# A change to a kernel

A Trainium2 kernel in raw Bass. Each change is traced through the code before it is run; then its result is given, and at the end why.

## The inputs

From the reference program:

~~~python
kernel_name = 'mk_sandwich_d1_jaxref_r4_703b8e'
_drawn_inputs = setup_inputs
def setup_inputs(seed: int=0):
    np.random.seed(seed)
    _w = jnp.asarray
    def _L0_attn_setup():
        import jax, jax.numpy as jnp
        import numpy as np
        B, L, D_MODEL, D_STATE = (8, 1024, 256, 64)
        key = jax.random.key(seed)
        k1, k2, k3, k4 = jax.random.split(key, 4)
        u = jax.random.normal(k1, (B, L, D_MODEL), dtype=jnp.float32)
        A_log = jnp.log(jnp.arange(1, D_STATE + 1, dtype=jnp.float32))
        D = jax.random.normal(k2, (D_MODEL,), dtype=jnp.float32)
        C_re = jax.random.normal(k3, (D_MODEL, D_STATE), dtype=jnp.float32)
        C_im = jax.random.normal(k4, (D_MODEL, D_STATE), dtype=jnp.float32)
        log_dt = jnp.log(jnp.full((D_MODEL,), 0.01, dtype=jnp.float32))
        return {'u': u, 'A_log': A_log, 'D': D, 'C_re': C_re, 'C_im': C_im, 'log_dt': log_dt}
    _L0_attn_in = _L0_attn_setup()
    def _L0_ffn_setup():
        import jax, jax.numpy as jnp
        import numpy as np
        E = 8
        K = 2
        DIM = 256
        DFF = 512
        def _moe(x, Wg, bg, w1, w2):
            B, S, D = x.shape
            t = x.reshape(-1, D)
            logits = t @ Wg.T + bg
            probs = jax.nn.softmax(logits, axis=-1)
            topw, topi = jax.lax.top_k(probs, K)
            topw = topw / jnp.sum(topw, axis=-1, keepdims=True)
            combine = jnp.sum(jax.nn.one_hot(topi, E, dtype=t.dtype) * topw[..., None], axis=1)
            def body(acc, packed):
                w1e, w2e, ce = packed
                h = t @ w1e.T
                gate, up = jnp.split(h, 2, axis=-1)
                a = jax.nn.silu(gate) * up
                o = a @ w2e.T
                return (acc + ce[:, None] * o, None)
            out, _ = jax.lax.scan(body, jnp.zeros_like(t), (w1, w2, combine.T))
            return out.reshape(B, S, D)
        key = jax.random.key(seed)
        ks = jax.random.split(key, 5)
        B, S = (4, 512)
        x = jax.random.normal(ks[0], (B, S, DIM), dtype=jnp.float32)
        Wg = jax.random.normal(ks[1], (E, DIM), dtype=jnp.float32) * 0.02
        bg = jax.random.normal(ks[2], (E,), dtype=jnp.float32) * 0.02
        w1 = jax.random.normal(ks[3], (E, DFF, DIM), dtype=jnp.float32) * 0.02
        w2 = jax.random.normal(ks[4], (E, DIM, DFF // 2), dtype=jnp.float32) * 0.02
        return {'x': x, 'Wg': Wg, 'bg': bg, 'w1': w1, 'w2': w2}
    _L0_ffn_in = _L0_ffn_setup()
    _d = {'L0_attn_u': _L0_attn_in['u'], 'L0_attn_A_log': _L0_attn_in['A_log'], 'L0_attn_D': _L0_attn_in['D'], 'L0_attn_C_re': _L0_attn_in['C_re'], 'L0_attn_C_im': _L0_attn_in['C_im'], 'L0_attn_log_dt': _L0_attn_in['log_dt'], 'L0_ffn_Wg': _L0_ffn_in['Wg'], 'L0_ffn_bg': _L0_ffn_in['bg'], 'L0_ffn_w1': _L0_ffn_in['w1'], 'L0_ffn_w2': _L0_ffn_in['w2']}
    _x0 = _d['L0_attn_u']
    _d['L0_attn_u'] = jax.random.normal(jax.random.fold_in(jax.random.key(seed), 1), (8, 2048, 256), dtype=_x0.dtype)
    del _x0
    return _d
def setup_inputs(seed=0):
    import zlib
    import numpy as np
    out = dict(_drawn_inputs(seed))
    spreads = {'L0_attn_log_dt': (-4.605170249938965, 0.2)}
    factors = {}
    for name, (base, spread) in spreads.items():
        noise = np.random.default_rng([zlib.crc32(name.encode()), seed]).standard_normal(out[name].shape)
        drawn = base * np.exp(spread * noise) if base else spread * noise
        out[name] = jnp.asarray(drawn.astype(out[name].dtype))
    for name, factor in factors.items():
        out[name] = (out[name] * factor).astype(out[name].dtype)
    return out
~~~

## The kernel

This version passes the check below. Parts that the changes do not touch are left out, as marked.

~~~python
from contextlib import ExitStack
import numpy as np
import concourse.bass as bass
from concourse import mybir
F32 = mybir.dt.float32
I32 = mybir.dt.int32
ALU = mybir.AluOpType
ACT = mybir.ActivationFunctionType
AX = mybir.AxisListType
PE, SP = mybir.EngineType.PE, mybir.EngineType.SP
P = 128
B, L, C = 8, 2048, 256
NS = 64
E, K2 = 8, 2
DFF = 512
HF = DFF // 2
CH = L // P
NT = B * CH
KC = C // P
GB = 4
NG = NT // GB
PARTS = 4
GP = NG // PARTS
TP = NT // PARTS
CAPT = TP + 1
CAPR = CAPT * P
MT = TP * K2 + E
MP = MT // 2
SG = 8
NSG = C // SG
PR = SG // 2
NQ = 16
EPS = 1e-5
class Steps:
    def __init__(self, engine, sem, per, at, done=0):
        self.engine, self.sem, self.per, self.at, self.done = engine, sem, per, at, done
    def __call__(self, instruction):
        instruction.then_inc(self.sem, 1)
        self.done += 1
    def wait(self):
        self.engine.wait_ge(self.sem, self.at * self.per + self.done)
    def end(self):
        assert self.done == self.per, (self.done, self.per)
def ssm_moe_block(nc, u, A_log, D, C_re, log_dt, Wg, bg, w1, w2, out):
    ctx = ExitStack()
    with ctx:
        def sem(name):
            return ctx.enter_context(nc.semaphore(name))
        def sems(name, n=2):
            return [sem(f"{name}{i}") for i in range(n)]
        def region(name, words, dt=F32):
            return ctx.enter_context(nc.sbuf_tensor(name, [P, words], dt))
        class Carve:
            def __init__(self, base, size):
                self.base, self.size, self.at = base, size, 0
            def take(self, *shape):
                n = int(np.prod(shape))
                v = self.base[:, self.at:self.at + n]
                self.at += n
                assert self.at <= self.size, (self.at, self.size)
                names = " ".join(f"d{i}" for i in range(len(shape)))
                if len(shape) == 1:
                    return v
                return v.rearrange(f"p ({names}) -> p {names}", **{f"d{i}": s for i, s in enumerate(shape)})
            def two(self, *shape):
                return [self.take(*shape), self.take(*shape)]
        def scratch(name, shape):
            return nc.dram_tensor(name, shape, F32, kind="Internal").ap()
# ... lines 69 to 77 left out
        PSZ = C * TP
        hid = region("hid", PARTS * PSZ)
        H = hid[:, :].rearrange("p (q c t) -> p q c t", q=PARTS, c=C)
# ... lines 81 to 86 left out
        before = small.take(P)
        ones = small.take(P)
# ... lines 89 to 103 left out
        chosen, seen = [small.two(E * GB) for _ in range(2)]
# ... lines 105 to 125 left out
        zero_row = tabs.take(C)
        tile_no = tabs.take(MT)
        steps_k = tabs.take(TP)
# ... lines 129 to 173 left out
        banks = ctx.enter_context(nc.psum_tensor("banks", [P, 8 * 512], F32))
        def bank(i, n=1):
            return banks[:, 512 * i:512 * (i + n)]
# ... lines 177 to 190 left out
        rp = [bank(7)[:, 2 * GB * E + 2 * E * i:2 * GB * E + 2 * E * i + 2 * E] for i in range(2)]
        passed = sem("passed")
        const_in, const_ready, exp_ready, table_ready, ct_psum = (
            sem("const_in"), sem("const_ready"), sem("exp_ready"), sem("table_ready"), sem("ct_psum"))
        a_loaded, a_dve, a_scale, a_done = sems("a_loaded", 4), sems("a_dve", 4), sems("a_scale", 4), sems("a_done", 4)
        k_arg, k_exp, k_mm = sems("k_arg"), sems("k_exp"), sems("k_mm")
        k_row, k_tr, k_ready, t_stored = sem("k_row"), sem("k_tr"), sem("k_ready"), sem("t_stored")
        w_loaded, w_psum, w_copied, w_stored = sem("w_loaded"), sem("w_psum"), sem("w_copied"), sem("w_stored")
        s_toep, s_arg, s_exp, s_coef = sems("s_toep"), sems("s_arg"), sems("s_exp"), sems("s_coef")
        s_in, s_state, s_out, s_copied = sems("s_in"), sems("s_state"), sems("s_out"), sems("s_copied")
        weights_in, tabs_ready = sem("weights_in"), sem("tabs_ready")
        b_x, b_saved, b_pre, b_rstd, b_y = sems("b_x"), sems("b_saved"), sems("b_pre"), sems("b_rstd"), sems("b_y")
        b_dve, b_eg = sems("b_dve"), sems("b_eg")
        b_tp, b_tT, b_lt, b_rank, b_sent = sems("b_tp"), sems("b_tT"), sems("b_lt"), sem("b_rank"), sems("b_sent")
        q_dve, q_padded = sem("q_dve"), sem("q_padded")
        m_in, m_xp, m_xT, m_h, m_gate, m_a = (
            sems("m_in"), sems("m_xp"), sems("m_xT"), sems("m_h"), sems("m_gate"), sems("m_a"))
        m_ap, m_aT, m_o, m_oc, m_out = sems("m_ap"), sems("m_aT"), sems("m_o"), sems("m_oc"), sems("m_out")
        f_x, f_idx, f_got, f_dve, f_scale, f_z, f_saved = (
            sems("f_x"), sems("f_idx"), sems("f_got"), sems("f_dve"), sems("f_scale"), sems("f_z"), sems("f_saved"))
        def apart(engine):
            engine.sem_inc(passed, 1)
        CONSTS = 20
        TABLES = 6
        K_STEPS = 3
        A_DVE = 11
        B_PRE = 25
        B_DVE = 31
        Q_DVE = 22
        F_DVE = 20
        B_VAR1, B_BIAS, B_SUM = 10, 11, 15
        B_ROWS, B_LG, B_GAP, B_SEEN, B_IDX = 4, 5, 13, 19, 28
        F_SUM, F_VAR, F_BIAS = 8, 18, 19
        ROUNDS = NG // 4
        K_ROUNDS = ROUNDS // 2
        K_HALF = K_ROUNDS // 2
        GU = GP // 2
        MU = MP // 2
        SENT = 16 * K2 * GB
        CY = 8
        NCY = GP // 2
        def after(engine, sem_, value):
            if not (isinstance(value, int) and value == 0):
                engine.wait_ge(sem_, value)
        def loop(engine, count, body):
            body(0)
            with engine.Fori(0, count - 1) as i:
                body(i + 1)
        def cycles(engine, cycle, m, b, f):
            first = m == 0 or b == 0 or f == 0
            if first:
                cycle(0, m, b, f, False)
            with engine.Fori(0, NCY - 1 - first) as i:
                cycle(i + 1 if first else i, m, b, f, False)
            cycle(NCY - 1, m, b, f, True)
        def following(i, b, last):
            return (b, i + 1) if not last else (b + 1, 0) if b + 1 < PARTS else None
        class Pair:
            def __init__(self, p, i, c):
                self.p, self.s, self.u, self.j = p, c % 2, MU * p + CY // 2 * i + c // 2, CY * i + c
        block = ctx.enter_context(nc.Block())
        @block.sync
        def _(sp):
# ... lines 254 to 262 left out
            def w_load(n):
                after(sp, w_psum, n)
                for v, w in ((wrow1, w1), (wrow2, w2)):
                    sp.dma_start(v, w.rearrange("e (j p) k -> p e j k", p=P)[:, bass.ds(n, 1)].rearrange("p o j k -> p (o j) k")).then_inc(w_loaded, 16)
            def w_store(n):
                sp.wait_ge(w_copied, 2 * n + 2)
                for v, w in ((wst1, w1_dram), (wst2, w2_dram)):
                    sp.dma_start(w[:, :, bass.ds(n, 1), :].rearrange("p k o n -> p k (o n)"), v).then_inc(w_stored, 16)
            def a_round(n, first=False, last=False):
                for s in range(4):
                    after(sp, a_done[s], n)
                    sp.dma_start(slots[:, s], u_rows[:, bass.ds(4 * GB * n + GB * s, GB), :]).then_inc(a_loaded[s], 16)
                if not first:
                    w_store(n - 1)
                if not last:
                    w_load(n + 1)
# ... lines 279 to 283 left out
            w_store(ROUNDS - 1)
            def b_load(n, s):
                after(sp, b_saved[s], 16 * n)
                if not isinstance(n, int):
                    apart(sp)
                after(sp, b_dve[s], B_DVE * (n - 1) + B_ROWS if not isinstance(n, int) or n else 0)
                sp.dma_start(slots[:, s], u_rows[:, bass.ds(2 * GB * n + GB * s, GB), :]).then_inc(b_x[s], 16)
            def b_save(n, s):
                sp.wait_ge(b_pre[s], B_PRE * n + B_SUM)
                sp.dma_start(x2_rows[:, bass.ds(2 * GB * n + GB * s, GB), :], slots[:, s]).then_inc(b_saved[s], 16)
# ... lines 294 to 308 left out
            def m_load(pair, tiles):
                after(sp, m_xp[pair.s], pair.u)
                if not isinstance(pair.u, int):
                    apart(sp)
                lists = list_dram[pair.p].rearrange("(n r) c -> n r c", r=P)
                for t, at in enumerate(tiles):
                    sp.dma_start(xin[pair.s][:, t, :], lists[bass.ds(at, 1)].rearrange("o r c -> r (o c)")).then_inc(m_in[pair.s], 16)
            def two_pairs(p, i, c):
                v = nc.values_load_multi_w_load_instructions(in_tile[0:1, p, bass.ds(2 * CY * i + 2 * c, 4)], engines=(SP,),
                                                             min_val=0, max_val=E * CAPT - 1)[1]
                return {c: v[0:2], c + 1: v[2:4]}
            def m_first(p):
                sp.wait_ge(q_dve, Q_DVE * p + 2)
                sp.wait_ge(tabs_ready, 3)
                for e in range(0, E, 4):
                    ends_at = nc.values_load_multi_w_load_instructions(idx_pad[0:1, e:e + 4], engines=(SP,), min_val=0, max_val=E * CAPR - P)[1]
                    for at in ends_at:
                        sp.dma_start(list_dram[p][bass.ds(at, P), :], zero_row).then_inc(q_padded, 16)
                sp.wait_ge(q_dve, Q_DVE * (p + 1))
                sp.wait_ge(q_padded, 16 * E * (p + 1))
                for s in range(2):
                    sp.wait_ge(b_sent[s], SENT * GU * (p + 1))
                tiles = two_pairs(p, 0, 0)
                tiles.update(two_pairs(p, 0, 2))
                for c in range(4):
                    m_load(Pair(p, 0, c), tiles[c])
            def f_store(n, s):
                sp.wait_ge(f_dve[s], F_DVE * (n + 1))
                sp.dma_start(out_rows[:, bass.ds(2 * GB * n + GB * s, GB), :], fx[s]).then_inc(f_saved[s], 16)
            def f_load(n, s):
                after(sp, f_saved[s], 16 * n)
                if not isinstance(n, int):
                    apart(sp)
                sp.wait_ge(b_saved[s], 16 * (n + 1))
                sp.dma_start(fx[s], x2_rows[:, bass.ds(2 * GB * n + GB * s, GB), :]).then_inc(f_x[s], 16)
            def cycle(i, m, b, f, last):
                tiles = {}
                ahead = b is not None and following(i, b, last) is not None
                for k in range(CY):
                    if m is not None:
                        if k % 2 == 0:
                            tiles.update(two_pairs(m, i, k + 4))
                        m_load(Pair(m, i, k + 4), tiles[k + 4])
                    if ahead and k == 1:
                        for s in range(2):
                            b_load(GU * b + i + 1, s)
                    if f is not None and k == 2 and not (f == 0 and isinstance(i, int) and i == 0):
                        f_store(GU * f + i - 1, 1)
                    if f is not None and k == 3:
                        for s in range(2):
                            f_load(GU * f + i, s)
                    if ahead and k in (5, 6):
                        b_save(GU * b + i + 1, k - 5)
                    if f is not None and k == 7:
                        f_store(GU * f + i, 0)
# ... lines 364 to 374 left out
        def _(pool):
# ... lines 376 to 391 left out
            def exponents(g, s, sem_):
                pool.tensor_tensor(arg[s], wd[:, bass.ds(PR * g, PR)].unsqueeze(2).broadcast_to([P, PR, P + 1]),
                                   iota_l.unsqueeze(1).broadcast_to([P, PR, P + 1]), ALU.mult).then_inc(sem_, 1)
            def power(of, sem_):
                pool.tensor_tensor(of[2], of[0], minus_half, ALU.pow).then_inc(sem_, 1)
            def a_round(n, with_k):
                for s in range(4):
                    if with_k:
                        for d in range(2):
                            after(pool, k_exp[d], 4 * n + s)
                            exponents(8 * n + 2 * s + d, d, k_arg[d])
                    pool.wait_ge(a_dve[s], A_DVE * n + A_DVE - 1)
                    power(norm4[s], a_scale[s])
# ... lines 405 to 412 left out
            def s_exponents(n):
                for s in range(2):
                    after(pool, s_exp[s], 2 * n)
                    pool.tensor_tensor(
                        vrow[s], dt_row[:, bass.ds(2 * SG * n + SG * s, SG)].rearrange("p (q m) -> p q m", m=2).unsqueeze(3).broadcast_to([P, PR, 2, NS]),
                        a_row.unsqueeze(1).unsqueeze(1).broadcast_to([P, PR, 2, NS]), ALU.mult).then_inc(s_arg[s], 1)
                    exponents(2 * n + s, s, s_arg[s])
            loop(pool, NSG // 2, s_exponents)
            def send(n, s):
                pool.wait_ge(b_dve[s], B_DVE * n + B_IDX)
                if not isinstance(n, int):
                    apart(pool)
                for k in range(K2):
                    for t in range(GB):
                        pool.indirect_dma_start(list_dram[send.part], bass.IndirectOffsetOnAxis(idx[s][:, k, t:t + 1], 0),
                                                slots[:, 2 + s, t, :], None).then_inc(b_sent[s], 16)
            def gather(n, s):
                after(pool, f_dve[s], F_DVE * n)
                pool.wait_ge(f_idx[s], n + 1)
                if not isinstance(n, int):
                    apart(pool)
                for k in range(K2):
                    for t in range(GB):
                        pool.indirect_dma_start(gat[s][:, k, t, :], None, eo_dram[gather.part],
                                                bass.IndirectOffsetOnAxis(idx_f[s][:, k, t:t + 1], 0)).then_inc(f_got[s], 16)
            def y_power(n, s):
                pool.wait_ge(b_pre[s], B_PRE * n + B_VAR1)
                power(norm4[s], b_rstd[s])
            def x_power(n, s):
                pool.wait_ge(b_pre[s], B_PRE * n + B_PRE)
                power(norm8[s], b_rstd[s])
            def share_power(n, s):
                pool.wait_ge(b_dve[s], B_DVE * n + B_GAP)
                pool.tensor_tensor(eg[s], e_base, gap[s], ALU.pow).then_inc(b_eg[s], 1)
            def o_power(n, s):
                pool.wait_ge(f_dve[s], F_DVE * n + F_VAR)
                power(norm4[2 + s], f_scale[s])
            def cycle(i, m, b, f, last):
                ahead = b is not None and following(i, b, last) is not None
                if b is not None:
                    nb, send.part = GU * b + i, b
                    for s in range(2):
                        if ahead:
                            y_power(nb + 1, s)
                        share_power(nb, s)
                if f is not None:
                    nf, gather.part = GU * f + i, f
                    o_power(nf, 0)
                if b is not None:
                    for s in range(2):
                        send(nb, s)
                        if ahead:
                            x_power(nb + 1, s)
                if f is not None:
                    o_power(nf, 1)
                    if not last:
                        for s in range(2):
                            gather(nf + 1, s)
            def first_gather(f):
                for s in range(2):
                    pool.wait_ge(m_out[s], 16 * MU * (f + 1))
                gather.part = f
                for s in range(2):
                    gather(GU * f, s)
            for s in range(2):
                y_power(0, s)
            for s in range(2):
                x_power(0, s)
            cycles(pool, cycle, None, 0, None)
            pool.memset(zero_row, 0.0).then_inc(tabs_ready, 1)
            pool.iota(tile_no, [[1, MT]], base=0, channel_multiplier=0, allow_small_or_imprecise_dtypes=True).then_inc(tabs_ready, 1)
            pool.iota(steps_k, [[P, TP]], base=0, channel_multiplier=0, allow_small_or_imprecise_dtypes=True).then_inc(tabs_ready, 1)
            for p in range(PARTS):
                if p == 1:
                    pool.wait_ge(q_dve, Q_DVE * 2)
                if p:
                    first_gather(p - 1)
                cycles(pool, cycle, p, p + 1 if p + 1 < PARTS else None, p - 1 if p else None)
            first_gather(PARTS - 1)
            cycles(pool, cycle, None, None, PARTS - 1)
        @block.scalar
        def _(act):
# ... lines 495 to 499 left out
            def store_blocks(q):
                h, first = divmod(C // NQ * q, P)
                act.wait_ge(k_ready, K_STEPS * (h + 1))
                v = k_pad[first:first + C // NQ, h, P - 1:2 * P - 1]
                skew = bass.AP(v.tensor, v.offset, [v.ap[0], [-1, P], [1, P]])
                act.dma_start(toep_dram[C // NQ * q:C // NQ * q + C // NQ], skew).then_inc(t_stored, 16)
# ... lines 506 to 525 left out
            def s_powers(n, s):
                act.wait_ge(s_arg[s], 2 * n + 1)
                after(act, s_in[s], n)
                act.activation(e1[s].rearrange("p q (h n) -> p q h n", h=3)[:, :, 0:3:2, :], vrow[s], ACT.Exp,
                               scale=rev_pos).then_inc(s_exp[s], 1)
                act.wait_ge(s_arg[s], 2 * n + 2)
                after(act, s_coef[s], 2 * n)
                act.activation(e2[s], arg[s], ACT.Exp, scale=-1.0).then_inc(s_exp[s], 1)
            def s_copy(n, s):
                act.wait_ge(s_out[s], n + 1)
                for m in range(2):
                    last = act.activation(
                        H[:, :, bass.ds(2 * SG * n + SG * s, SG), :].rearrange("p q (c m) t -> p m c q t", m=2)[:, m],
                        yp[s][:, m].rearrange("p c (q t) -> p c q t", q=PARTS), ACT.Copy)
                last.then_inc(s_copied[s], 1)
            s_powers(0, 0)
            s_powers(0, 1)
            def s_step(n):
                for s in range(2):
                    s_powers(n + 1, s)
                    s_copy(n, s)
# ... lines 547 to 549 left out
            for s in range(2):
                act.wait_ge(s_copied[s], NSG // 2)
            def b_apply(n, s):
                act.wait_ge(b_x[s], 16 * (n + 1))
                act.wait_ge(b_pre[s], B_PRE * n + B_BIAS)
                for t in range(GB):
                    last = act.activation(slots[:, s, t, :], slots[:, s, t, :], ACT.Identity, bias=norm4[s][3][:, t:t + 1])
                last.then_inc(b_y[s], 1)
            def b_copy(n, s):
                after(act, b_lt[1 - s], n + s)
                for h in range(2):
                    act.wait_ge(b_tp[s], 2 * n + h + 1)
                    act.activation(tTs[h], tp[h], ACT.Copy).then_inc(b_tT[s], 1)
            def m_xcopy(pair):
                act.wait_ge(m_xp[pair.s], pair.u + 1)
                after(act, m_h[pair.s], pair.u)
                act.activation(xT[pair.s], px, ACT.Copy).then_inc(m_xT[pair.s], 1)
            def m_silu(pair):
                act.wait_ge(m_h[pair.s], pair.u + 1)
                after(act, m_a[pair.s], pair.u)
                act.activation(gate[pair.s], ph[pair.s][:, :, 0:HF], ACT.Silu).then_inc(m_gate[pair.s], 1)
            def m_ocopy(pair):
                act.wait_ge(m_o[pair.s], pair.u + 1)
                after(act, m_out[pair.s], 16 * pair.u)
                act.activation(o_b[pair.s], po, ACT.Copy).then_inc(m_oc[pair.s], 1)
                act.wait_ge(m_oc[pair.s], pair.u + 1)
                eouts = eo_dram[pair.p].rearrange("(j t r) c -> r j t c", t=2, r=P)
                act.dma_start(eouts[:, bass.ds(pair.j, 1)].rearrange("r o t c -> r (o t) c"), o_b[pair.s]).then_inc(m_out[pair.s], 16)
            def f_apply(n, s):
                act.wait_ge(f_dve[s], F_DVE * n + F_BIAS)
                for t in range(GB):
                    last = act.activation(gat[s][:, 1, t, :], gat[s][:, 0, t, :], ACT.Identity,
                                          scale=norm4[2 + s][2][:, t:t + 1], bias=norm4[2 + s][3][:, t:t + 1])
                last.then_inc(f_z[s], 1)
            def cycle(i, m, b, f, last):
                ahead = b is not None and following(i, b, last) is not None
                for k in range(CY):
                    if m is not None:
                        m_silu(Pair(m, i, k + 2))
                        m_xcopy(Pair(m, i, k + 4))
                        m_ocopy(Pair(m, i, k))
                    if b is not None and k in (0, 1):
                        b_copy(GU * b + i, k)
                    if ahead and k in (2, 3):
                        b_apply(GU * b + i + 1, k - 2)
                    if f is not None and k in (5, 7):
                        f_apply(GU * f + i, (k - 5) // 2)
            for s in range(2):
                b_apply(0, s)
# ... lines 599 to 622 left out
        def _(dve):
            def moments(st, tiles, s, w, of):
                for t in range(GB):
                    st(dve.bn_stats(stats[w][s][:, t, :], tiles(t)))
# ... lines 627 to 647 left out
            st.end()
            def bias(st, of):
                st(dve.tensor_tensor(of[3], of[1], of[2], ALU.mult))
            def a_round(n):
                def a_moments(s):
                    dve.wait_ge(a_loaded[s], 16 * (n + 1))
                    moments(Steps(dve, a_dve[s], A_DVE, n), lambda t: slots[:, s, t, :], s % 2, s // 2, norm4[s])
                def a_bias(s):
                    st = Steps(dve, a_dve[s], A_DVE, n, A_DVE - 1)
                    dve.wait_ge(a_scale[s], n + 1)
                    st.wait()
                    bias(st, norm4[s])
                    st.end()
# ... lines 661 to 709 left out
            def bt(v):
                return v.unsqueeze(2).broadcast_to([P, GB, E])
            def be(v):
                return v.unsqueeze(1).broadcast_to([P, GB, E])
            def scan_out(p, i, s, t):
                return H[:, p, :, bass.ds(2 * GB * i + GB * s + t, 1)].rearrange("p c o -> p (c o)")
            def b_moments(p, i, s):
                n = GU * p + i
                after(dve, b_y[s], n)
                if not isinstance(n, int):
                    apart(dve)
                st = Steps(dve, b_pre[s], B_PRE, n)
                moments(st, lambda t: scan_out(p, i, s, t), s, 0, norm4[s])
                assert st.done == B_VAR1
            def b_bias(n, s):
                st = Steps(dve, b_pre[s], B_PRE, n, B_VAR1)
                dve.wait_ge(b_rstd[s], 2 * n + 1)
                st.wait()
                bias(st, norm4[s])
                assert st.done == B_BIAS
            def b_sum(p, i, s):
                n = GU * p + i
                st = Steps(dve, b_pre[s], B_PRE, n, B_BIAS)
                x = slots[:, s]
                dve.wait_ge(b_y[s], n + 1)
                if not isinstance(n, int):
                    apart(dve)
                for t in range(GB):
                    st(dve.scalar_tensor_tensor(x[:, t, :], scan_out(p, i, s, t), norm4[s][2][:, t:t + 1], x[:, t, :], ALU.mult, ALU.add))
                assert st.done == B_SUM
                st.wait()
                moments(st, lambda t: x[:, t, :], s, 1, norm8[s])
                st.end()
            def b_rows(n, s):
                st = Steps(dve, b_dve[s], B_DVE, n)
                x, rows = slots[:, s], slots[:, 2 + s]
                after(dve, b_sent[s], SENT * n)
                dve.wait_ge(b_rstd[s], 2 * n + 2)
                dve.wait_ge(b_pre[s], B_PRE * (n + 1))
                for t in range(GB):
                    st(dve.tensor_scalar(rows[:, t, :], x[:, t, :], norm8[s][1][:, t:t + 1], norm8[s][2][:, t:t + 1], ALU.add, ALU.mult))
                assert st.done == B_ROWS
            def b_choose(n, s):
                st = Steps(dve, b_dve[s], B_DVE, n, B_ROWS)
                dve.wait_ge(b_lt[s], n + 1)
                st(dve.tensor_tensor(lg[s], lp[s], be(bg_row), ALU.add))
                st.wait()
                st(dve.tensor_reduce(best[s], lg[s], AX.X, ALU.max))
                st.wait()
                st(dve.tensor_tensor(tmp[s], lg[s], bt(best[s]), ALU.is_equal))
                st.wait()
                st(dve.tensor_tensor(tmp2[s], tmp[s], be(rev_e), ALU.mult))
                st.wait()
                st(dve.tensor_reduce(pick[s], tmp2[s], AX.X, ALU.max))
                st.wait()
                st(dve.tensor_tensor(oh1[s], be(rev_e), bt(pick[s]), ALU.is_equal))
                st.wait()
                st(dve.scalar_tensor_tensor(lg2[s], oh1[s], -1e30, lg[s], ALU.mult, ALU.add))
                st.wait()
                st(dve.tensor_reduce(best2[s], lg2[s], AX.X, ALU.max))
                st.wait()
                st(dve.tensor_tensor(gap[s], best2[s], best[s], ALU.subtract))
                assert st.done == B_GAP
                st(dve.tensor_tensor(tmp[s], lg2[s], bt(best2[s]), ALU.is_equal))
                st.wait()
                st(dve.tensor_tensor(tmp2[s], tmp[s], be(rev_e), ALU.mult))
                st.wait()
                st(dve.tensor_reduce(pick[s], tmp2[s], AX.X, ALU.max))
                st.wait()
                st(dve.tensor_tensor(oh2[s], be(rev_e), bt(pick[s]), ALU.is_equal))
                st.wait()
                by_tile = chosen[s].rearrange("p (e t) -> p t e", e=E)
                st(dve.tensor_tensor(by_tile, oh1[s], oh2[s], ALU.add))
                st.wait()
                st(dve.tensor_tensor_scan(seen[s], scan_keep, chosen[s], 0.0, ALU.mult, ALU.add))
                assert st.done == B_SEEN
            def b_places(n, s):
                st = Steps(dve, b_dve[s], B_DVE, n, B_SEEN)
                by_tile = chosen[s].rearrange("p (e t) -> p t e", e=E)
                at = 2 * GB * n + GB * s
                st.wait()
                st(dve.tensor_tensor(pos[s], seen[s].rearrange("p (e t) -> p t e", e=E), by_tile, ALU.subtract))
                dve.wait_ge(b_rank, n + 1)
                st(dve.tensor_tensor(rank_base[s], rp[s][:, 0:E], run, ALU.add))
                st.wait()
                st(dve.tensor_tensor(pos[s], pos[s], be(rank_base[s]), ALU.add))
                st(dve.tensor_tensor(run, rp[s][:, E:2 * E], run, ALU.add))
                st.wait()
                st(dve.tensor_tensor(tmp[s], oh1[s], pos[s], ALU.mult))
                st(dve.tensor_tensor(tmp2[s], oh2[s], pos[s], ALU.mult))
                st.wait()
                st(dve.tensor_reduce(slot_tab[:, 0, bass.ds(at, GB)], tmp[s], AX.X, ALU.add))
                st(dve.tensor_reduce(slot_tab[:, 1, bass.ds(at, GB)], tmp2[s], AX.X, ALU.add))
                st.wait()
                after(dve, b_sent[s], SENT * n)
                st(dve.tensor_scalar(idx[s], slot_tab[:, :, bass.ds(at, GB)], 0.0, None, ALU.add))
                assert st.done == B_IDX
            def b_shares(n, s):
                st = Steps(dve, b_dve[s], B_DVE, n, B_IDX)
                at = 2 * GB * n + GB * s
                dve.wait_ge(b_eg[s], n + 1)
                st(dve.tensor_scalar(wsum[s], eg[s], 1.0, None, ALU.add))
                st.wait()
                st(dve.reciprocal(w_tab[:, 0, bass.ds(at, GB)], wsum[s]))
                st.wait()
                st(dve.tensor_tensor(w_tab[:, 1, bass.ds(at, GB)], w_tab[:, 0, bass.ds(at, GB)], eg[s], ALU.mult))
                st.end()
                st.wait()
# ... lines 818 to 862 left out
            def m_mul(pair):
                dve.wait_ge(m_gate[pair.s], pair.u + 1)
                after(dve, m_ap[pair.s], pair.u)
                dve.tensor_tensor(act_b[pair.s], gate[pair.s], ph[pair.s][:, :, HF:DFF], ALU.mult).then_inc(m_a[pair.s], 1)
            def m_acopy(pair):
                dve.wait_ge(m_ap[pair.s], pair.u + 1)
                after(dve, m_o[pair.s], pair.u)
                dve.tensor_copy(aT[pair.s], pa).then_inc(m_aT[pair.s], 1)
            def f_places(n, s):
                after(dve, f_got[s], SENT * n)
                if not isinstance(n, int):
                    apart(dve)
                dve.tensor_copy(idx_f[s], slot_tab_i[:, :, bass.ds(2 * GB * n + GB * s, GB)]).then_inc(f_idx[s], 1)
            def f_sum(n, s):
                st = Steps(dve, f_dve[s], F_DVE, n)
                at = 2 * GB * n + GB * s
                dve.wait_ge(f_got[s], SENT * (n + 1))
                for t in range(GB):
                    st(dve.tensor_scalar(gat[s][:, 0, t, :], gat[s][:, 0, t, :], w_tab[:, 0, bass.ds(at + t, 1)], None, ALU.mult))
                st.wait()
                for t in range(GB):
                    st(dve.scalar_tensor_tensor(gat[s][:, 0, t, :], gat[s][:, 1, t, :], w_tab[:, 1, bass.ds(at + t, 1)],
                                                gat[s][:, 0, t, :], ALU.mult, ALU.add))
                assert st.done == F_SUM
            def f_moments(n, s):
                st = Steps(dve, f_dve[s], F_DVE, n, F_SUM)
                st.wait()
                moments(st, lambda t: gat[s][:, 0, t, :], s, 2, norm4[2 + s])
                assert st.done == F_VAR
            def f_bias(n, s):
                st = Steps(dve, f_dve[s], F_DVE, n, F_VAR)
                dve.wait_ge(f_scale[s], n + 1)
                st.wait()
                bias(st, norm4[2 + s])
                assert st.done == F_BIAS
            def f_add(n, s):
                st = Steps(dve, f_dve[s], F_DVE, n, F_BIAS)
                dve.wait_ge(f_x[s], 16 * (n + 1))
                dve.wait_ge(f_z[s], n + 1)
                st(dve.tensor_tensor(fx[s], fx[s], gat[s][:, 1], ALU.add))
                st.end()
            def cycle(i, m, b, f, last):
                nb = GU * b + i if b is not None else None
                nf = GU * f + i if f is not None else None
                to = following(i, b, last) if b is not None else None
                for k in range(CY):
                    if f is not None and k == 7:
                        f_bias(nf, 1)
                    if m is not None:
                        m_acopy(Pair(m, i, k + 1))
                        m_mul(Pair(m, i, k + 2))
                    if b is not None:
                        if k == 0:
                            b_rows(nb, 0)
                            b_rows(nb, 1)
                        elif k in (1, 2):
                            b_choose(nb, k - 1)
                        elif k == 3:
                            b_places(nb, 0)
                            b_places(nb, 1)
                        elif k == 4:
                            b_shares(nb, 0)
                            b_shares(nb, 1)
                    if to:
                        if k in (0, 1):
                            b_moments(*to, k)
                        elif k in (2, 3):
                            b_bias(nb + 1, k - 2)
                        elif k in (4, 5):
                            b_sum(*to, k - 4)
                    if f is not None:
                        if k == 2:
                            f_sum(nf, 0)
                        elif k == 3:
                            f_moments(nf, 0)
                        elif k == 4:
                            f_bias(nf, 0)
                        elif k == 5:
                            f_sum(nf, 1)
                            if not last:
                                f_places(nf + 1, 0)
                                f_places(nf + 1, 1)
                        elif k == 6:
                            f_moments(nf, 1)
                            f_add(nf, 0)
                        elif k == 7:
                            f_add(nf, 1)
# ... lines 950 to 957 left out
            cycles(dve, cycle, None, 0, None)
            dve.wait_ge(tabs_ready, 3)
            tile_table(0)
            for p in range(PARTS):
# ... lines 962 to 983 left out
        def _(pe):
# ... lines 985 to 990 left out
            def w_transpose(n):
                pe.wait_ge(w_loaded, 32 * (n + 1))
                after(pe, w_copied, 2 * n)
                for k in range(KC):
                    for j in range(DFF // P):
                        pe.transpose(wp1[:, k, P * j:P * j + P], wrow1[:, j, P * k:P * k + P], ident)
                    for j in range(C // P):
                        last = pe.transpose(wp2[:, k, P * j:P * j + P], wrow2[:, j, P * k:P * k + P], ident)
                last.then_inc(w_psum, 1)
# ... lines 1000 to 1021 left out
            def channel(m):
                return H[:, :, bass.ds(m, 1), :].rearrange("p q o t -> p q (o t)")
            def s_inputs(n, s):
                pe.wait_ge(s_exp[s], 2 * n + 1)
                after(pe, s_state[s], n)
                for q in range(PR):
                    for m in range(2):
                        last = pe.matmul(xp[s][:, q, :].rearrange("p (q t) -> p q t", q=PARTS), e1[s][:, q, NS * m:NS * m + P],
                                         channel(2 * SG * n + SG * s + 2 * q + m), start=(m == 0), stop=(m == 1))
                last.then_inc(s_in[s], 1)
# ... lines 1032 to 1046 left out
            def s_step(n):
                s_inputs(n, 1)
                s_outputs(n, 0)
                s_inputs(n + 1, 0)
                s_outputs(n, 1)
# ... lines 1052 to 1055 left out
            for s in range(2):
                pe.wait_ge(s_copied[s], NSG // 2)
            def b_transpose(n, s, over):
                pe.wait_ge(b_dve[s], B_DVE * n + B_ROWS)
                for h in range(2):
                    if over is None:
                        after(pe, b_tT[1 - s], 2 * (n + s))
                    else:
                        pe.wait_ge((m_xT, m_aT)[h][over[h].s], over[h].u + 1)
                    for t in range(2):
                        for k in range(KC):
                            last = pe.transpose(tp[h][:, t, k, :], slots[:, 2 + s, 2 * h + t, P * k:P * k + P], ident)
                    last.then_inc(b_tp[s], 1)
            def b_logits(n, s):
                if s == 0:
                    after(pe, b_dve[1], B_DVE * n)
                else:
                    pe.wait_ge(b_dve[0], B_DVE * n + B_LG)
                for t in range(GB):
                    if t % 2 == 0:
                        pe.wait_ge(b_tT[s], 2 * n + t // 2 + 1)
                    for k in range(KC):
                        last = pe.matmul(lp[s][:, t, :], tTs[t // 2][:, t % 2, k, :], wgT[:, k, :], start=(k == 0), stop=(k == KC - 1))
                last.then_inc(b_lt[s], 1)
            def b_ranks(n):
                for s in range(2):
                    pe.wait_ge(b_dve[s], B_DVE * n + B_SEEN)
                for s in range(2):
                    for v, w in ((before, 0), (ones, 1)):
                        last = pe.matmul(rp[s][:, E * w:E * w + E], v, seen[s].rearrange("p (e t) -> p e t", e=E)[:, :, GB - 1],
                                         start=True, stop=True)
                last.then_inc(b_rank, 1)
            def two_pairs(p, i, c):
                v = nc.values_load_multi_w_load_instructions(tile_e[0:1, p, bass.ds(2 * CY * i + 2 * c, 4)], engines=(PE,),
                                                             min_val=0, max_val=E - 1)[1]
                return {c: v[0:2], c + 1: v[2:4]}
            def m_xtr(pair):
                pe.wait_ge(m_in[pair.s], 32 * (pair.u + 1))
                after(pe, m_xT[1 - pair.s], pair.u + pair.s)
                for t in range(2):
                    for k in range(KC):
                        last = pe.transpose(px[:, t, k, :], xin[pair.s][:, t, P * k:P * k + P], ident)
                last.then_inc(m_xp[pair.s], 1)
            def m_up(pair, experts):
                pe.wait_ge(m_xT[pair.s], pair.u + 1)
                after(pe, m_a[pair.s], pair.u)
                for t, e in enumerate(experts):
                    for k in range(KC):
                        last = pe.matmul(ph[pair.s][:, t, :], xT[pair.s][:, t, k, :], W1[:, k, bass.ds(e, 1), :].rearrange("p o n -> p (o n)"),
                                         start=(k == 0), stop=(k == KC - 1))
                last.then_inc(m_h[pair.s], 1)
            def m_atr(pair):
                pe.wait_ge(m_a[pair.s], pair.u + 1)
                after(pe, m_aT[1 - pair.s], pair.u + pair.s)
                for t in range(2):
                    for k in range(KC):
                        last = pe.transpose(pa[:, t, k, :], act_b[pair.s][:, t, P * k:P * k + P], ident)
                last.then_inc(m_ap[pair.s], 1)
            def m_down(pair, experts):
                pe.wait_ge(m_aT[pair.s], pair.u + 1)
                after(pe, m_oc[1 - pair.s], pair.u + pair.s)
                for t, e in enumerate(experts):
                    for k in range(KC):
                        last = pe.matmul(po[:, t, :], aT[pair.s][:, t, k, :], W2[:, k, bass.ds(e, 1), :].rearrange("p o n -> p (o n)"),
                                         start=(k == 0), stop=(k == KC - 1))
                last.then_inc(m_o[pair.s], 1)
            def cycle(i, m, b, f, last):
                nb = GU * b + i if b is not None else None
                of = {}
                for k in range(CY):
                    if m is not None:
                        if k == 0:
                            of.update(two_pairs(m, i, 0))
                        if k % 2 == 0:
                            of.update(two_pairs(m, i, k + 2))
                        m_up(Pair(m, i, k + 2), of[k + 2])
                        if b is not None and k in (1, 2):
                            pe.wait_ge(b_tT[k - 1], 2 * nb + 2)
                        m_atr(Pair(m, i, k + 1))
                    if b is not None and k in (1, 2):
                        b_logits(nb, k - 1)
                    if m is not None:
                        m_xtr(Pair(m, i, k + 4))
                        m_down(Pair(m, i, k), of[k])
                    if b is not None and k in (0, 1):
                        b_transpose(nb, k, None if m is None else (Pair(m, i, k + 4), Pair(m, i, k + 1)))
                    if b is not None and k == 2:
                        b_ranks(nb)
            cycles(pe, cycle, None, 0, None)
            pe.wait_ge(weights_in, 32)
            pe.wait_ge(b_tT[1], 2 * GU)
            for p in range(PARTS):
                pairs = [Pair(p, 0, c) for c in range(MP)]
                if p == 0:
# ... lines 1150 to 1174 left out
_INS = ["L0_attn_u", "L0_attn_A_log", "L0_attn_D", "L0_attn_C_re", "L0_attn_log_dt",
        "L0_ffn_Wg", "L0_ffn_bg", "L0_ffn_w1", "L0_ffn_w2"]
_OUTS = [((B, L, C), "float32")]
def kernel(**inputs):
# ... lines 1179 to 1182 left out
    for name in _INS:
        a = np.ascontiguousarray(inputs[name])
        arrays[f"in_{name}_dram"] = a
        args.append(nc.dram_tensor(f"in_{name}_dram", a.shape, mybir.dt.from_np(a.dtype), kind="ExternalInput").ap())
    for i, (shape, dtype) in enumerate(_OUTS):
        args.append(nc.dram_tensor(f"out_{i}_dram", shape, mybir.dt.from_np(np.dtype(dtype)), kind="ExternalOutput").ap())
# ... lines 1189 to 1192 left out
~~~

## The check

Each version is built for the chip and then run in the instruction-level simulator with its race detector on. The run must end, and the outputs must be finite and agree with the reference within bounds. A version can fail by a data race, a semaphore race, a deadlock, NaN or inf, wrong values, a read of memory that it has not written, or a refusal by the build. The simulator fills memory that was never written with NaN and refuses most reads of bytes that still belong to an earlier tile.

## Change 1, to the kernel above

~~~diff
--- before.py
+++ after.py
@@ -201,7 +201,7 @@
         weights_in, tabs_ready = sem("weights_in"), sem("tabs_ready")
         b_x, b_saved, b_pre, b_rstd, b_y = sems("b_x"), sems("b_saved"), sems("b_pre"), sems("b_rstd"), sems("b_y")
         b_dve, b_eg = sems("b_dve"), sems("b_eg")
-        b_tp, b_tT, b_lt, b_rank, b_sent = sems("b_tp"), sems("b_tT"), sems("b_lt"), sem("b_rank"), sems("b_sent")
+        b_tp, b_tT, b_lt, b_rank, b_sent = sems("b_tp"), sems("b_tT"), sems("b_lt"), sems("b_rank"), sems("b_sent")
         q_dve, q_padded = sem("q_dve"), sem("q_padded")
         m_in, m_xp, m_xT, m_h, m_gate, m_a = (
             sems("m_in"), sems("m_xp"), sems("m_xT"), sems("m_h"), sems("m_gate"), sems("m_a"))
@@ -219,7 +219,7 @@
         Q_DVE = 22
         F_DVE = 20
         B_VAR1, B_BIAS, B_SUM = 10, 11, 15
-        B_ROWS, B_LG, B_GAP, B_SEEN, B_IDX = 4, 5, 13, 19, 28
+        B_ROWS, B_LG, B_GAP, B_SEEN, B_RUN, B_IDX = 4, 5, 13, 19, 23, 28
         F_SUM, F_VAR, F_BIAS = 8, 18, 19
         ROUNDS = NG // 4
         K_ROUNDS = ROUNDS // 2
@@ -435,6 +435,10 @@
                     for t in range(GB):
                         pool.indirect_dma_start(gat[s][:, k, t, :], None, eo_dram[gather.part],
                                                 bass.IndirectOffsetOnAxis(idx_f[s][:, k, t:t + 1], 0)).then_inc(f_got[s], 16)
+            def make_constants():
+                pool.memset(zero_row, 0.0).then_inc(tabs_ready, 1)
+                pool.iota(tile_no, [[1, MT]], base=0, channel_multiplier=0, allow_small_or_imprecise_dtypes=True).then_inc(tabs_ready, 1)
+                pool.iota(steps_k, [[P, TP]], base=0, channel_multiplier=0, allow_small_or_imprecise_dtypes=True).then_inc(tabs_ready, 1)
             def y_power(n, s):
                 pool.wait_ge(b_pre[s], B_PRE * n + B_VAR1)
                 power(norm4[s], b_rstd[s])
@@ -449,6 +453,23 @@
                 power(norm4[2 + s], f_scale[s])
             def cycle(i, m, b, f, last):
                 ahead = b is not None and following(i, b, last) is not None
+                if b == 0 and last:
+                    make_constants()
+                if m is None and b is not None:
+                    nb, send.part = GU * b + i, b
+                    for s in range(2):
+                        y_power(nb + 1, s)
+                        share_power(nb, s)
+                        send(nb, s)
+                        x_power(nb + 1, s)
+                    return
+                if m is None:
+                    nf, gather.part = GU * f + i, f
+                    for s in range(2):
+                        o_power(nf, s)
+                        if not last:
+                            gather(nf + 1, s)
+                    return
                 if b is not None:
                     nb, send.part = GU * b + i, b
                     for s in range(2):
@@ -479,9 +500,6 @@
             for s in range(2):
                 x_power(0, s)
             cycles(pool, cycle, None, 0, None)
-            pool.memset(zero_row, 0.0).then_inc(tabs_ready, 1)
-            pool.iota(tile_no, [[1, MT]], base=0, channel_multiplier=0, allow_small_or_imprecise_dtypes=True).then_inc(tabs_ready, 1)
-            pool.iota(steps_k, [[P, TP]], base=0, channel_multiplier=0, allow_small_or_imprecise_dtypes=True).then_inc(tabs_ready, 1)
             for p in range(PARTS):
                 if p == 1:
                     pool.wait_ge(q_dve, Q_DVE * 2)
@@ -789,11 +807,12 @@
                 at = 2 * GB * n + GB * s
                 st.wait()
                 st(dve.tensor_tensor(pos[s], seen[s].rearrange("p (e t) -> p t e", e=E), by_tile, ALU.subtract))
-                dve.wait_ge(b_rank, n + 1)
+                dve.wait_ge(b_rank[s], n + 1)
                 st(dve.tensor_tensor(rank_base[s], rp[s][:, 0:E], run, ALU.add))
                 st.wait()
                 st(dve.tensor_tensor(pos[s], pos[s], be(rank_base[s]), ALU.add))
                 st(dve.tensor_tensor(run, rp[s][:, E:2 * E], run, ALU.add))
+                assert st.done == B_RUN
                 st.wait()
                 st(dve.tensor_tensor(tmp[s], oh1[s], pos[s], ALU.mult))
                 st(dve.tensor_tensor(tmp2[s], oh2[s], pos[s], ALU.mult))
@@ -905,6 +924,25 @@
                 nb = GU * b + i if b is not None else None
                 nf = GU * f + i if f is not None else None
                 to = following(i, b, last) if b is not None else None
+                if m is None and b is not None:
+                    for s in range(2):
+                        b_rows(nb, s)
+                        b_moments(*to, s)
+                        b_choose(nb, s)
+                        b_places(nb, s)
+                        b_bias(nb + 1, s)
+                        b_shares(nb, s)
+                        b_sum(*to, s)
+                    return
+                if m is None:
+                    for s in range(2):
+                        f_sum(nf, s)
+                        f_moments(nf, s)
+                        if not last:
+                            f_places(nf + 1, s)
+                        f_bias(nf, s)
+                        f_add(nf, s)
+                    return
                 for k in range(CY):
                     if f is not None and k == 7:
                         f_bias(nf, 1)
@@ -1066,25 +1104,25 @@
                         for k in range(KC):
                             last = pe.transpose(tp[h][:, t, k, :], slots[:, 2 + s, 2 * h + t, P * k:P * k + P], ident)
                     last.then_inc(b_tp[s], 1)
-            def b_logits(n, s):
-                if s == 0:
-                    after(pe, b_dve[1], B_DVE * n)
-                else:
-                    pe.wait_ge(b_dve[0], B_DVE * n + B_LG)
+            def b_logits(n, s, alone):
+                if s == 1:
+                    pe.wait_ge(b_dve[0], B_DVE * n + (B_RUN if alone else B_LG))
+                elif not isinstance(n, int) or n:
+                    pe.wait_ge(b_dve[1], B_DVE * (n - 1) + B_RUN)
                 for t in range(GB):
                     if t % 2 == 0:
                         pe.wait_ge(b_tT[s], 2 * n + t // 2 + 1)
                     for k in range(KC):
                         last = pe.matmul(lp[s][:, t, :], tTs[t // 2][:, t % 2, k, :], wgT[:, k, :], start=(k == 0), stop=(k == KC - 1))
                 last.then_inc(b_lt[s], 1)
-            def b_ranks(n):
-                for s in range(2):
-                    pe.wait_ge(b_dve[s], B_DVE * n + B_SEEN)
-                for s in range(2):
-                    for v, w in ((before, 0), (ones, 1)):
-                        last = pe.matmul(rp[s][:, E * w:E * w + E], v, seen[s].rearrange("p (e t) -> p e t", e=E)[:, :, GB - 1],
-                                         start=True, stop=True)
-                last.then_inc(b_rank, 1)
+            def b_ranks(n, s, alone):
+                pe.wait_ge(b_dve[s], B_DVE * n + B_SEEN)
+                if not alone:
+                    pe.wait_ge(b_dve[1 - s], B_DVE * n + (B_LG if s == 0 else B_RUN))
+                for v, w in ((before, 0), (ones, 1)):
+                    last = pe.matmul(rp[s][:, E * w:E * w + E], v, seen[s].rearrange("p (e t) -> p e t", e=E)[:, :, GB - 1],
+                                     start=True, stop=True)
+                last.then_inc(b_rank[s], 1)
             def two_pairs(p, i, c):
                 v = nc.values_load_multi_w_load_instructions(tile_e[0:1, p, bass.ds(2 * CY * i + 2 * c, 4)], engines=(PE,),
                                                              min_val=0, max_val=E - 1)[1]
@@ -1122,6 +1160,12 @@
             def cycle(i, m, b, f, last):
                 nb = GU * b + i if b is not None else None
                 of = {}
+                if m is None:
+                    for s in range(2):
+                        b_transpose(nb, s, None)
+                        b_logits(nb, s, True)
+                        b_ranks(nb, s, True)
+                    return
                 for k in range(CY):
                     if m is not None:
                         if k == 0:
@@ -1133,14 +1177,15 @@
                             pe.wait_ge(b_tT[k - 1], 2 * nb + 2)
                         m_atr(Pair(m, i, k + 1))
                     if b is not None and k in (1, 2):
-                        b_logits(nb, k - 1)
+                        b_logits(nb, k - 1, False)
                     if m is not None:
                         m_xtr(Pair(m, i, k + 4))
                         m_down(Pair(m, i, k), of[k])
                     if b is not None and k in (0, 1):
                         b_transpose(nb, k, None if m is None else (Pair(m, i, k + 4), Pair(m, i, k + 1)))
                     if b is not None and k == 2:
-                        b_ranks(nb)
+                        b_ranks(nb, 0, False)
+                        b_ranks(nb, 1, False)
             cycles(pe, cycle, None, 0, None)
             pe.wait_ge(weights_in, 32)
             pe.wait_ge(b_tT[1], 2 * GU)
~~~

### Trace

1. Hunks in order.
 - `b_rank` turns from one semaphore into two.
 - `B_RUN = 23` is added between B_SEEN (19) and B_IDX (28).
 - Pool: `make_constants` holds the memset of `zero_row` and the two iotas, with three increments of `tabs_ready`. It is called when `b == 0 and last`, and the copy after the first `cycles` goes.
 - Pool `cycle`: for m None with b, each s runs y_power, share_power, send, x_power. For m None without b, each s runs o_power, gather.
 - Vector `b_places`: waits `b_rank[s]` and asserts B_RUN.
 - Vector `cycle`: for m None with b, each s runs the whole chain b_rows, b_moments, b_choose, b_places, b_bias, b_shares, b_sum. The f-only branch is similar.
 - TensorE: `b_logits` and `b_ranks` get an `alone` argument and per-s waits, and the m None branch goes s by s over `tp`, `lp[s]`, `rp[s]`. The mixed branch calls `b_ranks` twice.
 - No hunk falls inside the ScalarE or SP blocks.

2. Sizes. NT = 8*16 = 128, NG = 32, GP = 8, and GU = NCY = 4. The first call `cycles(engine, cycle, None, 0, None)` has `first` true, so it runs cycle(0), two trips of the Fori with i+1 = 1, 2, and cycle(3) with last true. `following(3, 0, True)` gives (1, 0), so `to` is never None there and `b_moments(*to, s)` unpacks.

3. Does B_RUN match the count? `b_places` starts at 19. `pos` makes 20, `rank_base` 21, `pos` 22 and `run` 23. Then `tmp`, `tmp2`, two reduces and `idx` make 24 to 28 = B_IDX. The asserts hold.

4. Do the new `b_rank[s]` values match? Each `b_ranks(n, s, ...)` increments `b_rank[s]` once per n, and `dve.wait_ge(b_rank[s], n + 1)` follows that count. In the mixed branch both calls sit at k == 2, so each counter still gains one per cycle.

5. PSUM, bank 7 holding `rp`. In the alone branch the order on TensorE is logits 0, ranks 0, logits 1, ranks 1. `b_ranks(n, 0, True)` waits `b_dve[0]` at B_SEEN, after the Vector engine's read of `lp[0]` (B_LG). `b_logits(n, 1, True)` waits for B_RUN of s = 0, after both reads of `rp[0]`, at steps 21 and 23. `b_ranks(n, 1, True)` waits for B_SEEN of s = 1. `b_logits(n+1, 0, ...)` waits `b_dve[1]` at 31*n + 23, after the reads of `rp[1]`. In the mixed branch, ranks 0 waits for B_LG of s = 1 and ranks 1 for B_RUN of s = 0. Engine writes and reads of that bank are therefore separated by waits, as the Trainium skill's PSUM page asks per bank and quadrant.

6. Trace of the first cycle, n = 0, s = 0, with all engines. Vector: `b_rows(0, 0)` brings `b_dve[0]` to 4. `b_moments(0, 1, 0)` has n = 1 and waits `b_y[0]` at 1, given by `b_apply(0, 0)` before the cycles; it brings `b_pre[0]` to 25 + 10 = 35. TensorE `b_transpose(0, 0, None)` waits `b_dve[0]` at 4 and gives `b_tp[0]` = 2 in two steps. ScalarE `b_copy(0, 0)` copies both halves. `b_logits(0, 0, True)` gives `b_lt[0]` = 1. `b_choose(0, 0)` then runs to 19, ranks 0 fires, and `b_places(0, 0)` reaches 28.

7. Continuing with Pool. `y_power(1, 0)` waits `b_pre[0]` at 25 + 10 = 35, which is met; it makes `b_rstd[0]` = 3 after the prologue's two powers. `share_power(0, 0)` waits `b_dve[0]` at 13, which is met. Vector `b_bias(1, 0)` waits `b_rstd[0]` at 2*1 + 1 = 3, met; `b_shares(0, 0)` waits `b_eg[0]` at 1, met. Pool `send(0, 0)` has B_IDX. Nothing stops up to this point, as far as the printed lines go; the Vector prologue and the tail of `moments` are left out.

8. Next Vector instruction group: `b_sum(0, 1, 0)`, n = 1, with `dve.wait_ge(b_y[s], n + 1)`: `b_y[0]` must reach 2. Who gives the second increment? Only `b_apply(1, 0)`, through `last.then_inc(b_y[s], 1)`. In the unchanged ScalarE `cycle`, with m None, the order is k = 0: `b_copy(0, 0)`; k = 1: `b_copy(0, 1)`; k = 2: `b_apply(1, 0)`; k = 3: `b_apply(1, 1)`. So `b_copy(0, 1)` must get past its waits first. The Trainium skill's TensorE page calls the ScalarE and VectorE queues strict FIFO, so `b_apply(1, 0)` cannot overtake.

9. What does `b_copy(0, 1)` need? `after(act, b_lt[0], 0 + 1)` is met by step 6. Then `act.wait_ge(b_tp[s], 2 * n + h + 1)` needs `b_tp[1]` at 1. That comes only from TensorE's `b_transpose(0, 1, None)`, which opens with `pe.wait_ge(b_dve[s], B_DVE * n + B_ROWS)`, that is `b_dve[1]` at 4. Its four increments come from `b_rows(0, 1)` on the Vector engine.

10. Where is `b_rows(0, 1)` now? The new branch runs `for s in range(2)` around the whole chain, so it comes after `b_sum(*to, 0)`. The Vector engine sits in `b_sum(0, 1, 0)` and never reaches it. Before the change, `if k == 0:` issued `b_rows(nb, 0)` and `b_rows(nb, 1)` together, long before `b_sum` at k = 4, so ScalarE could always get past `b_copy(n, 1)`. The ring is closed: Vector `b_sum(1, 0)` waits for ScalarE `b_apply(1, 0)`, behind `b_copy(0, 1)`, which waits for TensorE `b_transpose(0, 1)`, which waits for Vector `b_rows(0, 1)`, behind `b_sum(1, 0)`.

11. Can any other increment break the ring? `b_y[0]` at that wait holds 1, from `b_apply(0, 0)` alone. `b_dve[1]` is 0, as n = 0 is the first cycle and prologue calls with `b_dve` would break the `Steps` counts. `b_tp[1]` is 0. The ScalarE lines after `b_apply(0, s)` are left out, but `cycle` is printed and no hunk alters it. SP is no exit either: it issues `b_load(1, 0)` first, which waits `b_dve[0]` at 4, then `b_load(1, 1)`, which waits `b_dve[1]` at 4 and joins the stall.

12. Remaining places. `make_constants` is issued at cycle(3), earlier than before by one cycle's Pool work; whether the carved table region shares bytes with anything is decided in left-out lines, and it is not reached. The f-only branch: `f_add(nf, 0)` needs `f_apply(nf, 0)`, which ScalarE runs at k = 5 ahead of `f_apply(nf, 1)`; `o_power(nf, 0)` precedes `gather(nf+1, 0)`, whose `f_dve[0]` value is reached by `f_add(nf, 0)`. That branch has no such ring.

13. Weighing. The circular wait of steps 8 to 11 stands in the very first routing cycle and depends on program order alone, so every schedule meets it. No race shows before it in the changed lines. The forecast is that all engines stop in cycle 0 of the first part, with the Vector engine waiting on `b_y[0]`.

Verdict before the run: it deadlocks (chance of passing: 3 in 100).

### Result

The version deadlocked.

~~~text
DeadlockException: Deadlock detected!
simulate(): machine quiescent with 18 timeline(s) still parked — deadlock:
  core 0 I-13885: parked on SemWait { wait: SyncWait { sync_type: semaphore, id: 165, ant_name: Some("b_dve1"), wait_mode: sem_ge_imm, wait_value: Some(4), wait_reg: None }, receive_overhead_ns: 12 }
  core 0 I-234: parked on SemWait { wait: SyncWait { sync_type: semaphore, id: 165, ant_name: Some("b_dve1"), wait_mode: sem_ge_imm, wait_value: Some(4), wait_reg: None }, receive_overhead_ns: 0 }
  core 0 I-4488: parked on SemWait { wait: SyncWait { sync_type: semaphore, id: 158, ant_name: Some("b_pre0"), wait_mode: sem_ge_imm, wait_value: Some(50), wait_reg: None }, receive_overhead_ns: 35 }
  core 0 I-6226: parked on SemWait { wait: SyncWait { sync_type: semaphore, id: 169, ant_name: Some("b_tp1"), wait_mode: sem_ge_imm, wait_value: Some(1), wait_reg: None }, receive_overhead_ns: 8 }
  core 0 I-8637: parked on SemWait { wait: SyncWait { sync_type: semaphore, id: 162, ant_name: Some("b_y0"), wait_mode: sem_ge_imm, wait_value: Some(2), wait_reg: None }, receive_overhead_ns: 7 }
[cut]
~~~

## Trying a fix

Step 10 found this ring: `b_y0` at 2 is `b_sum(0, 1, 0)`, `b_tp1` at 1 is `b_copy(0, 1)`, and `b_dve1` at 4 is the missing `b_rows(0, 1)`. `b_pre0` at 50 is `x_power(1, 0)`. ScalarE must follow the new per-`s` order, which keeps the change.

~~~diff
--- before.py
+++ after.py
@@ -602,4 +602,9 @@
             def cycle(i, m, b, f, last):
                 ahead = b is not None and following(i, b, last) is not None
+                if m is None and b is not None:
+                    for s in range(2):
+                        b_copy(GU * b + i, s)
+                        b_apply(GU * b + i + 1, s)
+                    return
                 for k in range(CY):
                     if m is not None:
~~~

`b_apply(1, 0)` needs only `b_load(1, 0)` and `b_bias(1, 0)`, both free of s = 1, so `b_sum(0, 1, 0)` can finish and `b_rows(0, 1)` follows. SP's loads and saves fit that order, and every count stays as it was. The remaining risk is the early `make_constants`, whose region is left out; `x_power(3, 1)` already orders it after the last `b_sum` of part 0. Left-out lines keep a modest doubt. Chance of passing: 86 in 100.

The patched version deadlocked.

~~~text
DeadlockException: Deadlock detected!
simulate(): machine quiescent with 13 timeline(s) still parked — deadlock:
  Core 0: PE waits for DVE, DVE waits for PE.
  The program has branches, so an instruction said to be still to come may never run.
  Core 0: PE is stuck at I-14593 (Matmult, kernel.py:1128): b_dve0 (Sem164) is 143 and must be >= 147. DVE I-9482 (TensorTensor, kernel.py:814) would add 1, but comes 4 instructions after I-9476, where DVE is stuck; 228 more instructions would add to it.
  Core 0: DVE is stuck at I-9476 (EventSemaphore, just before kernel.py:894): m_ap0 (Sem192) is 2 and must be >= 3. PE I-14630 (Matmult, kernel.py:1155) would add 1, but comes 15 instructions after I-14593, where PE is stuck; 41 more instructions would add to it.
[cut]
~~~

### A second try, on top of the first

The first ring is gone: `b_dve0` at 143 = 31*4 + 19 shows the four alone cycles done and B_SEEN reached in the first mixed one. A second ring, hidden until now, shows. At k == 2, TensorE stands in `b_ranks(4, 1, False)`, waiting for 147 = 31*4 + B_RUN. Only `b_places(4, 0)` gives that, at k == 3 on the Vector engine, behind `m_acopy(Pair(0, 0, 4))`. That call has s = 0 and u = 2, so it waits for `m_ap0` at 3, given by `m_atr` at k == 3, behind `b_ranks`. The added B_RUN wait in the mixed branch set it off. The wait keeps the bank-7 write off the reads of `rp[0]`, so it must stay; the call has to move behind TensorE's k == 3 expert work.

~~~diff
--- before.py
+++ after.py
@@ -1191,4 +1191,5 @@
                     if b is not None and k == 2:
                         b_ranks(nb, 0, False)
+                    if b is not None and k == 3:
                         b_ranks(nb, 1, False)
             cycles(pe, cycle, None, 0, None)
~~~

At k == 3 TensorE first issues `m_up` for c = 5 and `m_atr` for c = 4, so `m_acopy` and `m_mul` pass and `b_places(nb, 0)` reaches B_RUN with only `b_rank[0]`. `m_xtr` and `m_down` before the call need ScalarE and Vector work that precedes `b_places`. Each counter still gains one per cycle, and every bank-7 wait stays. The remaining doubt is a race or ring in later, untried parts or in left-out lines. Chance of passing: 87 in 100.

The patched version passed the check.

The run confirms both moves together; the patched version was not run on a chip. They cure both rings and keep `b_rank[s]` and the per-`s` branches. Given up: `b_ranks(nb, 1, False)` now stands behind TensorE's k == 3 expert work. "ScalarE must follow" is too strong: both `b_rows` calls first would also break that ring. "so it must stay" is too: the original separated bank 7 with one `b_rank` after both pairs of rank matmuls. With the wait kept, the call need not stand behind all of the k == 3 expert work either: what the Vector engine needs ahead of `b_places` there is `m_up` and `m_atr`, not `m_xtr` or `m_down`.

## Why change 1 failed

In the passing kernel both `b_rows` calls at k = 0 kept the same ScalarE order safe: `b_transpose(n, 1, ...)` and `b_copy(n, 1)` could pass before any `b_sum`. An increment queued on an in-order engine behind a wait that depends on it never comes. The rule comes from the code's semaphores plus the Trainium skill's statement that ScalarE and VectorE queues are strict FIFO.

The second ring falls under the same rule, between two stages of a mixed cycle. A wait at TensorE's stage k may count a Vector increment of stage k + 1 only if nothing ahead of that increment on the Vector engine needs work that TensorE issues after the wait. The original `b_ranks` at k == 2 waited only for B_SEEN of both `s`, which `b_choose` gives by the end of k = 2, and its one increment of `b_rank` held back both `b_places` calls.

A chip would hang too (not run).

The trace in hindsight. Steps 8 to 10 decided the case, and they hold. Step 7 leaned on left-out prologue lines, which the reached `b_y0` wait confirms.

The trace missed a second ring, which the first try uncovered in the first mixed cycle. Step 5 checked only that waits separate the accesses to the bank, and step 4 only that each counter gains one per cycle; neither asked whether B_RUN of `s` = 0 can be reached while TensorE is still at k == 2. The forecast of the first try passed over it too.

To carry over. When a loop body on one in-order engine is regrouped from stage by stage to buffer by buffer, check the unchanged loops of its partner engines for an order that still interleaves the buffers. For each new wait, also check that its increment is not queued behind work that the waiting engine issues later.
